# A change to a kernel

A Trainium2 kernel in raw Bass. Each change is traced through the code before it is run; then its result is given, and at the end why.

## The inputs

From the reference program:

~~~python
kernel_name = 'mk_hybrid_d1_jaxref_r8_48b586'
~~~

The reference program's inputs, by name, type and shape:

~~~text
L0_attn_a_x: float32 [8, 256, 512]
L0_attn_a_Win: float32 [64, 512]
L0_attn_a_bin: float32 [64]
L0_attn_a_ln1_w: float32 [4, 64]
L0_attn_a_ln1_b: float32 [4, 64]
L0_attn_a_phz_re: float32 [4, 64]
L0_attn_a_phz_im: float32 [4, 64]
L0_attn_a_lc_re: float32 [4, 64]
L0_attn_a_lc_im: float32 [4, 64]
L0_attn_a_sc_lin: float32 [4, 64]
L0_attn_a_ln2_w: float32 [4, 64]
L0_attn_a_ln2_b: float32 [4, 64]
L0_attn_a_W1: float32 [4, 256, 64]
L0_attn_a_b1: float32 [4, 256]
L0_attn_a_W2: float32 [4, 64, 256]
L0_attn_a_b2: float32 [4, 64]
L0_attn_a_lnl_w: float32 [64]
L0_attn_a_lnl_b: float32 [64]
L0_attn_a_Wout: float32 [512, 64]
L0_attn_a_bout: float32 [512]
L0_attn_b_Wq: float32 [4096, 512]
L0_attn_b_Wk: float32 [1024, 512]
L0_attn_b_Wv: float32 [1024, 512]
L0_attn_b_Wo: float32 [512, 4096]
L0_attn_b_q_norm_w: float32 [128]
L0_attn_b_k_norm_w: float32 [128]
L0_ffn_gate_w: float32 [1792, 512]
L0_ffn_gate_su: float32 [1792, 4]
L0_ffn_gate_sv: float32 [4, 512]
L0_ffn_up_w: float32 [1792, 512]
L0_ffn_up_su: float32 [1792, 4]
L0_ffn_up_sv: float32 [4, 512]
L0_ffn_down_w: float32 [512, 1792]
L0_ffn_down_su: float32 [512, 4]
L0_ffn_down_sv: float32 [4, 1792]
~~~

## The kernel

This version passes the check below. Parts that the changes do not touch are left out, as marked.

~~~python
from contextlib import ExitStack
import math
import numpy as np
import concourse.bass as bass
from concourse import mybir
F32 = mybir.dt.float32
F32R = mybir.dt.float32r
ALU = mybir.AluOpType
ACT = mybir.ActivationFunctionType
AX = mybir.AxisListType
P = 128
BATCH, SEQ, DM = 8, 256, 512
# ... lines 13 to 18 left out
DEPTH, DIM, DFF = 4, 64, 256
# ... lines 20 to 24 left out
GRP = HEADS // KVH
STILES = SEQ // P
SC = P + SEQ
# ... lines 28 to 49 left out
    def add(self, key, engine, us, after=(), urgent=5, takes=None, leaves=None):
        self.steps[key] = (engine, us, [a if isinstance(a[0], tuple) else (a, None) for a in after], urgent, takes, leaves)
# ... lines 52 to 94 left out
        self.place, self.before, holder = {}, {}, {}
# ... lines 96 to 137 left out
def hybrid_block(nc, x_in, win, vecs, b1, w1, w2, wout, bout, ffn_w, lr_long, lr_short, wqkv, wo, qk_w, out, weff_gu, weff_dn, weff_s, weff_q, weff_x):
    with ExitStack() as ctx:
# ... lines 140 to 148 left out
        def sem(name):
            return ctx.enter_context(nc.semaphore(name))
        pe, act, dve, pool, sp = nc.tensor, nc.scalar, nc.vector, nc.gpsimd, nc.sync
        psum = ctx.enter_context(nc.psum_tensor("psum", [P, 8, 512], F32))
# ... lines 153 to 160 left out
        low_done = sem("low_done")
# ... lines 162 to 165 left out
        vec_in, win_in, small_in, w2_in, wout_in, lr_in = (sem(n) for n in (
            "vec_in", "win_in", "small_in", "w2_in", "wout_in", "lr_in"))
        x_in_sem = [sem(f"x_in{c}") for c in range(NBLK)]
        x_tile_in = [sem(f"x_tile_in{t}") for t in range(TPB)]
        raw_in = [sem(f"raw_in{r}") for r in range(2)]
        gu_out, dn_out, gu_in, dn_in = ([sem(f"{n}{r}") for r in range(WSLOTS)] for n in ("gu_out", "dn_out", "gu_in", "dn_in"))
        kvq_in = sem("kvq_in")
        qw_in, xs_in, xs_out = [sem(f"qw_in{r}") for r in range(7)], [sem(f"xs_in{r}") for r in range(2)], sem("xs_out")
        wo_in = [sem(f"wo_in{h}") for h in range(2)]
        x_out = sem("x_out")
        const_done, zero_done, prep_dve, base_done, inv_abs, rho_in, rho_done, rot_done, tab0_dve, tabs_dve = (
            sem(n) for n in ("const_done", "zero_done", "prep_dve", "base_done", "inv_abs", "rho_in", "rho_done",
                             "rot_done", "tab0_dve", "tabs_dve"))
        fold_mm, fold_dve, fold_act, winc_done, scan0_done, lr_hi_done, lr_lo_done = (sem(n) for n in (
            "fold_mm", "fold_dve", "fold_act", "winc_done", "scan0_done", "lr_hi_done", "lr_lo_done"))
        bn_done, turn_step, ln_part, ln_act = (sem(n) for n in ("bn_done", "turn_step", "ln_part", "ln_act"))
        ln_done = [sem(f"ln_done{r}") for r in range(4)]
        inv_half = sem("inv_half")
        inv_done = [sem(f"inv_done{r}") for r in range(4)]
        stk_pe = [sem(f"stk_pe{s}") for s in range(NBLK)]
        stk_act = [sem(f"stk_act{s}") for s in range(NBLK)]
        stk_dve = [sem(f"stk_dve{s}") for s in range(NBLK)]
        stk_pool = [sem(f"stk_pool{s}") for s in range(NBLK)]
        scale_mm, aux_free, row_done, tile_mm, tile_hi = (sem(n) for n in (
            "scale_mm", "aux_free", "row_done", "tile_mm", "tile_hi"))
        w_sum, w_comb, s_out = (sem(n) for n in ("w_sum", "w_comb", "s_out"))
        gu_hi, gu_lo, dn_hi, dn_lo = (sem(n) for n in ("gu_hi", "gu_lo", "dn_hi", "dn_lo"))
        gate_mm, up_mm, dn_mm, dn_part = (sem(n) for n in ("gate_mm", "up_mm", "dn_mm", "dn_part"))
        gate_done, d_done, d_hi, d_lo, fx_done = (sem(n) for n in ("gate_done", "d_done", "d_hi", "d_lo", "fx_done"))
        copied2, prep2_dve, pair_step, prod_mm, sums2, sb_done, db_done = (sem(n) for n in (
            "copied2", "prep2_dve", "pair_step", "prod_mm", "sums2", "sb_done", "db_done"))
# ... lines 197 to 203 stand in the diff
            "pT_mm", "pT_hi", "pT_lo", "at_mm", "oT_hi", "oT_lo", "o_mm", "o_add"))
        wo_hi, wo_lo = sem("wo_hi"), sem("wo_lo")
        rel_done, kw_mask_done, alibi_done = (sem(n) for n in ("rel_done", "kw_mask_done", "alibi_done"))
        def sb1(name, shape, dt=F32):
            return place("phase1", name, shape, dt)
        win_c = sb1("win_c", [P, KC, DIM])
        vec = sb1("vec", [P, NVEC])
        vec_c = sb1("vec_c", [P, NVEC])
        b1_sb = sb1("b1_sb", [P, DEPTH, FC])
        w1_sb = sb1("w1_sb", [P, DEPTH, DFF])
        w2_c = sb1("w2_c", [P, DEPTH * FC, DIM])
        wout_sb = sb1("wout_sb", [P, DM])
        bout_sb = sb1("bout_sb", [P, DM])
        center = sb1("center", [P, P])
        center_s = sb1("center_s", [P, DEPTH, P])
        blk_mean = sb1("blk_mean", [P, NG2])
        rot = sb1("rot", [P, 2, DEPTH, SEQ])
# ... lines 221 to 237 left out
        F1["xT"] = [[sb1(f"xT{s}{part}", [P, KC, BLK], F32R) for part in "hl"] for s in range(2)]
        F1["gate"] = sb1("gate", [P, 2, BLK])
        F1["d"] = sb1("d", [P, BLK])
        F1["dT"] = [[sb1(f"dT{s}{part}", [P, BLK], F32R) for part in "hl"] for s in range(2)]
# ... lines 242 to 250 left out
        wsums, sums = stage[:, 0, 0:2 * DM], stage[:, 1, 0:2 * DM]
# ... lines 252 to 257 left out
        x_hl = [place("stack_left", f"x_part_{part}", [P, 7 * KC // 2 * P], F32R) for part in "hl"]
# ... lines 259 to 390 left out
        def ffn_steps(o):
            fill, last = 9, None
            for n in range(NBLK * IC):
                T, i = divmod(n, IC)
                made = n < IC
                if made:
                    before = [("gulo", n - 2, 0), ("dnlo", n - 2, 0)] if n >= 2 else [(("begin", 0, 0), 16.0)]
                    o.add(("fetch", n, 0), "sp", 0.7, before, 3)
                    for part in range(3):
                        chain = [("scale", n, part - 1)] if part else [("scale", n - 1, 2)] if n else []
                        o.add(("scale", n, part), "pe", 0.45 if part < 2 else 0.23, [("lr", 2, 0), ("lr", 2, 1), ("lr", 3, 0), ("lr", 3, 1),
                              ("lr", 3, 2), (("fetch", n, 0), 6.5)] + chain, 3, ("bank", 1))
                        o.add(("smul", n, part), "dve", 0.69, [("scale", n, part), (("fetch", n, 0), 6.5)], 3, None,
                              ("scale", n, part))
# ... lines 405 to 450 left out
        def projection_steps(o):
# ... lines 452 to 475 left out
                    o.add(("ahi", q, 0), "act", 2.1, [("acomb", q, 0)] + ([(("asv", q - 1, 0), 6.0)] if q else []), 6)
                    o.add(("alo", q, 0), "dve", 2.1, [("ahi", q, 0)], 6)
                    o.add(("asv", q, 0), "sp", 1.4, [("alo", q, 0)], 6)
            for j in range(8):
                o.add(("early", 0, j), "sp", 0.7, [(("early", 0, j - 1), 3.8)] if j else [
                    (("qsv", GROUPS1 - 1, 6), 6.0), (("asv", SEQS1 - 1, 0), 6.0)], 7)
            products = (1, 7, 6, 5, 2, 4, 3)
            sums = (("u2", 6, "prcopy"), ("u3", 7, None), ("c22", 5, None), ("c11", 2, None), ("u4", 5, None), ("c21", 4, None),
                    ("c12", 3, None))
            last_reader = {1: ("prcopy", 0, 0)} | {m: ("sum", 0, n) for n, m, _ in sums}
            for j, m in enumerate(products):
                o.add(("qkv", 0, m), "pe", 1.05, [(("early", 0, j + 1), 10.0)] + ([("qkv", 0, products[j - 1])] if j else [
                    (("early", 0, 0), 10.0)]), 7, ("bank", 1))
            o.add(("prcopy", 0, 0), "act", 0.45, [("qkv", 0, 1)], 7, None, ("qkv", 0, 1))
            for j, (n, m, _) in enumerate(sums):
                o.add(("sum", 0, n), "dve", 0.5, [("qkv", 0, m), ("sum", 0, sums[j - 1][0]) if j else ("prcopy", 0, 0)], 7, None,
                      ("qkv", 0, m) if last_reader[m] == ("sum", 0, n) else None)
# ... lines 493 to 502 stand in the diff
        set_up_steps(first)
        for s in range(NS):
            stack_steps(first, s)
        for T in range(NBLK):
            norm_steps(first, 1, T, [("xadd", T, j % SJ) for j in range(TPB)])
            block_steps(first, T)
            if T < NBLK - 1:
                norm_steps(first, 2, T, [("fx", T, j) for j in range(TPB)])
        ffn_steps(first)
        projection_steps(first)
        order1 = first.ordered(patient=PATIENT)
        PRODUCTS = (1, 6, 7, 5, 2, 4, 3)
        PAIRS, HALF = NBLK // 2, 2 * TPB
        def pair_steps(o, B):
            for n in range(HALF):
                j, q = n // 2 + n % 2 * TPB, n // 2
                ring = [("plo", B, q - 2)] if q > 1 else []
# ... lines 520 to 531 left out
        def second_steps(o):
            last, n_down = None, 0
            for B in range(PAIRS):
                for i in range(IC):
# ... lines 536 to 540 left out
                    then = {1: [("c11", n - 1, 0)], 6: [("u2", n - 1, 0)], 7: [("c21", n - 1, 0)], 5: [("c12", n - 1, 0)]} if n else {}
                    first_ones = [("plo", B, TPB - 1)] if i == 0 and B else []
                    then |= {2: [("p1", n, 0)], 4: [("u3", n, 0)], 3: [("c22", n, 0), ("u4", n, 0)]}
                    for m in PRODUCTS:
                        o.add(("prod", n, m), "pe", 1.37, here + first_ones + then.get(m, []) + ([last] if last else []), 5)
                        last = ("prod", n, m)
                        for name, engine, of, old in {
                                1: [("p1", "act", [], ["u2", "c11"])], 6: [("u2", "dve", ["p1"], ["u3", "u4"])],
                                7: [("u3", "dve", ["u2"], ["c22", "c21"])],
                                5: [("c22", "dve", ["u3"], ["db"]), ("u4", "dve", ["u2"], ["c12"])],
                                2: [("c11", "dve", ["p1"], ["da"]), ("sa", "act", ["c11"], [])],
                                4: [("c21", "dve", ["u3"], ["da"])],
                                3: [("c12", "dve", ["u4"], ["db"]), ("sb", "act", ["c12"], [])]}[m]:
                            o.add((name, n, 0), engine, 0.69 if engine == "dve" else 0.6, [last] + [(e, n, 0) for e in of] + (
                                [(e, n - 1, 0) for e in old] if n else []), 2)
                    o.add(("da", n, 0), "dve", 0.55, [("sa", n, 0), ("c21", n, 0)] + ([("dlo2", n_down - 1, 0)] if n_down else []), 2)
# ... lines 557 to 569 left out
        def down_step(o, m, last):
# ... lines 571 to 574 left out
            for h in range(2):
                free = []
                if i == 0:
                    n = (H // 2 + 1) * IC - 1
                    free = [("c11", n, 0), ("c21", n, 0), ("c12", n, 0)] if H % 2 else \
# ... lines 580 to 614 left out
        def wait_bank(key):
            for name, a, b in first.before.get(key, ()):
# ... lines 617 to 622 left out
                elif name == "sum":
                    pe.wait_ge(c_done, summed(a, b))
# ... lines 625 to 800 left out
        def pe_sequence(q, j):
            if q < SEQS1:
                wait_bank(("axT", q, j))
            else:
                pe.wait_ge(c_done, summed(q - 2, ("c11", "c21")[j]))
# ... lines 806 to 842 left out
        def sp_sequence(q):
            sp.wait_ge(a_dve, A_DVE["alo", q, 0 if q < SEQS1 else 2])
            for part in range(2):
                sp.dma_start(weff_x[q][:, part, :], sequence_memory(q)[2 + part].bitcast(F32)).then_inc(xs_out, 16)
# ... lines 847 to 872 left out
        def sp_phase1():
# ... lines 874 to 886 left out
            for what, a, b in order1["sp"]:
# ... lines 888 to 899 left out
                elif what == "saves":
                    sp.wait_ge(gu_lo, a + 1)
                    for part, sums in enumerate((sums_hi, sums_lo)):
                        sp.dma_start(weff_s[a - IC][:, part, :], sums.bitcast(F32)).then_inc(s_out, 16)
# ... lines 904 to 913 left out
        def pool_ln_inverse(r, h, n=1):
# ... lines 915 to 926 left out
            last = pool.tensor_tensor(ln_rstd[:, tiles], ln_var[:, tiles], mneg_half[:, 0:2 * n], ALU.pow)
# ... lines 928 to 934 left out
        def pool_weight_sums(n):
            a11, a12, a21, a22 = (wsums[:, k * DM // 2:(k + 1) * DM // 2] for k in range(4))
            s1, s2, s3, s4 = (sums[:, k * DM // 2:(k + 1) * DM // 2] for k in range(4))
# ... lines 938 to 946 left out
        def pool_phase1():
# ... lines 948 to 955 left out
            for g in range(NG2):
                rows = slice(g * DIM, (g + 1) * DIM)
                pool.memset(blk_mean[rows, g:g + 1], 1.0 / DIM).then_inc(const_done, 1)
                pool.memset(center[rows, rows], -1.0 / DIM).then_inc(const_done, 1)
# ... lines 960 to 981 left out
            for what, a, b in order1["pool"]:
                q = a % SETS
                if what == "ri":
                    pool.wait_ge(base_done, 1)
                    pool.wait_ge(const_done, 3)
                    pool.tensor_tensor(C("ri"), C("q"), mneg_half[:, 0:DEPTH], ALU.pow).then_inc(inv_abs, 1)
# ... lines 988 to 991 left out
                elif what == "rstd":
                    pool.wait_ge(stk_dve[a], ON_DVE[a]["eps", b])
                    pool.tensor_tensor(srstd[:, a, :], svar[:, a, :], mneg_half[:, 0:SJ * NG2],
                                       ALU.pow).then_inc(stk_pool[a], 1)
# ... lines 996 to 1007 left out
                elif what in ("nrm", "qsc"):
# ... lines 1009 to 1018 left out
        def act_ffn(what, a, b):
# ... lines 1020 to 1059 left out
            elif what == "shi":
# ... lines 1061 to 1066 left out
                act.activation(sums_hi, sums, ACT.Copy).then_inc(gu_hi, 1)
# ... lines 1068 to 1078 left out
        def act_phase1():
            act.dma_start(vec[DIM:P, :], vecs).then_inc(vec_in, 16)
            act.dma_start(win_c[:], win.rearrange("(k p) d -> p k d", p=P)).then_inc(win_in, 16)
            for g in range(NG2):
                rows = slice(g * DIM, (g + 1) * DIM)
                act.dma_start(w1_sb[rows, :, :], w1).then_inc(small_in, 16)
            act.dma_start(b1_sb[:], b1).then_inc(small_in, 16)
            act.dma_start(w2_c[:], w2).then_inc(w2_in, 16)
            for g in range(NG2):
                rows = slice(g * DIM, (g + 1) * DIM)
                act.dma_start(wout_sb[rows, :], wout).then_inc(wout_in, 16)
            act.dma_start(bout_sb[:], bout.partition_broadcast(P)).then_inc(wout_in, 16)
            for what, a, b in order1["act"]:
# ... lines 1092 to 1155 left out
                elif what in ("prcopy", "sqr", "vhi", "ksc"):
# ... lines 1157 to 1186 left out
        def dve_ffn(what, a, b):
# ... lines 1188 to 1199 left out
            elif what == "smul":
                part = stage[:, a % 2, b * DM:(b + 1) * DM]
                dve.wait_ge(scale_mm, 3 * a + b + 1)
                dve.wait_ge(raw_in[a % 2], 16 * (a // 2 + 1))
                dve.tensor_tensor(part, part, psum[:, spare(("scale", a, b)), :], ALU.mult).then_inc(aux_free, 1)
# ... lines 1205 to 1242 left out
            elif what == "slo":
                dve.wait_ge(gu_hi, a + 1)
                dve.tensor_tensor(sums_lo, sums, sums_hi.bitcast(F32), ALU.subtract).then_inc(gu_lo, 1)
# ... lines 1246 to 1352 left out
        def dve_phase1():
            dve.memset(long_raw, 0.0).then_inc(zero_done, 1)
            step(dve.memset(sm[:], 0.0))
            for what, a, b in order1["dve"]:
# ... lines 1357 to 1442 left out
                elif what in ("sum", "vlo", "qsc"):
# ... lines 1444 to 1522 left out
        def pe_phase1():
            pe.wait_ge(const_done, 10)
            for what, a, b in order1["pe"]:
# ... lines 1526 to 1586 left out
                elif what == "w1":
# ... lines 1588 to 1590 left out
                    for c in range(FC):
                        for g in range(NG2):
                            rows = slice(g * DIM, (g + 1) * DIM)
                            ins = pe.matmul(psum[:, bank + g, c * SW:(c + 1) * SW], w1_sb[rows, b, c * P:(c + 1) * P],
                                            buf_e[q][rows, :], start=True, stop=True)
# ... lines 1596 to 1609 left out
                elif what == "out":
# ... lines 1611 to 1613 left out
                    for g in range(NG2):
                        rows = slice(g * DIM, (g + 1) * DIM)
                        ins = pe.matmul(psum[:, bank + g, :], buf_e[q][rows, b * P:(b + 1) * P], wout_sb[rows, :],
# ... lines 1617 to 1637 left out
        xw = [sb3(f"xw_{part}", [P, 7, KC // 2, BLK], F32R) for part in "hl"]
# ... lines 1639 to 1655 left out
        dT2 = [[sb3(f"dTb{r}{part}", [P, BLK], F32R) for part in "hl"] for r in range(DRING)]
        def sb2(name, shape, dt=F32):
            return place("phase2", name, shape, dt)
        xs_first = sb2("xs0", [P, 2, 7, KC // 2, P], F32R)
        qw = [sb2(f"qw{r}", [P, 2, KC // 2, KVQ // 2], F32R) for r in range(7)]
        vv = [[sb2(f"v0_{p}", [P, STILES, HD], F32R) for p in "hl"]]
        assert cursor["phase2"] <= placed["wgu0"]
        xs = [xs_first, sb2("xs1", [P, 2, 7, KC // 2, P], F32R)]
        qt2 = sb2("qt2", [P, 2, KC // 2, KVQ // 2])
        q_parts2 = [sb2("q_parts2", [P, 2, KC // 2, KVQ // 2], F32R)]
        wo_s = [sb2(f"wo_{p}", [P, GRP, DM], F32R) for p in "hl"]
        kT_both = sb2("kT", [P, 2, SEQ], F32R)
        kT = [kT_both[:, part, :] for part in range(2)]
        assert rows_end <= placed["wo_h"] and cursor["phase2"] <= placed["xT0h"]
        cursor["phase2"] = placed["xT0h"]
        pr1, su2, su3, su4 = (sb2(n, [P, KVQ // 2]) for n in ("pr1", "su2", "su3", "su4"))
        cc = sb2("cc", [P, STILES, 2, KVQ // 2])
        assert placed["pr1"] <= placed["wS0"] and placed["wS0"] + 2 * 8 * P * 4 <= cursor["phase2"]
# ... lines 1674 to 1679 stand in the diff
        oT = [sb2(f"oT_{p}", [P, GRP, SEQ], F32R) for p in "hl"]
        biased = sb2("biased", [P, 2, SC])
        low_bias = sb2("low_bias", [P, 2, P])
        prob = sb2("prob", [P, GRP, SC])
        pT = [sb2(f"pT_{p}", [P, 2, SC], F32R) for p in "hl"]
        xf2 = [stage[:, 0, 0:2 * DM].rearrange("p (t k c) -> p t k c", t=2, k=KC), over("xf2", [P, 2, KC, P], F32, "qt2")[:]]
        xt2 = [stage[:, 1, 0:2 * DM].rearrange("p (t k c) -> p t k c", t=4, k=KC // 2),
               over("xt2", [P, 4, KC // 2, P], F32, "q_parts2")[:]]
        xn_a = stage[:, 0, 2 * DM:3 * DM]
        alibi = sb2("alibi", [P, GRP, SC])
        rel = sb2("rel", [P, SC])
        future = sb2("future", [P, SC])
        qkw = stage[:, 1, 2 * DM:2 * DM + 2]
        kw = sb2("kw", [P, 1])
        SSQ = (STILES + GRP, STILES)
        nmax = sb2("nmax", [P, GRP, STILES])
        esum = sb2("esum", [P, GRP, STILES])
        rsum = sb2("rsum", [P, GRP, STILES])
        KV, QB, WO = 4, (5, 6), 7
        PART = ((0, P), (P, SC))
# ... lines 1700 to 1712 stand in the diff
        PROJECTING = ("qkv", "prcopy", "sum", "sqr", "nrm", "ksc", "qsc", "vhi", "vlo", "kT", "kThi", "kTlo", "qT", "qThi", "qTlo")
        ATTENDING = ("sc", "bias", "exp", "rsum", "norm", "pT", "pThi", "pTlo", "at", "oThi", "oTlo", "outa", "out", "oadd")
        def besides(engine, where, u):
            g, b = divmod(u, BATCH)
            steps = []
            if where == "set0" and engine == "act" and b == 0:
                steps += [("swo", g, 0), ("swo", g, 1)]
            if where in ("set0", "sums") and engine == "pool" and b == 0:
                steps.append(("swo", g, 0 if where == "set0" else 1))
            if where in ("set0", "set1") and engine == "dve" and b == BATCH - 1 and g + 1 < KVH:
                steps += [("alibi", g + 1, hd) for hd in ((0, 1) if where == "set0" else (2, 3))]
            if where == "set1" and engine == "dve":
                if UNITS - 7 <= u < UNITS - 3:
                    steps.append(("ln", (3, STILES * (u - UNITS + 7)), STILES))
            if where in ("set0", "set1") and engine == "dve" and u == 0:
                first_tile = NT - TPB + (2 if where == "set1" else 0)
                steps.append(("ln", (2, first_tile), 2))
            if engine == "pool":
                if where == "sums" and u == 1:
                    steps.append(("inv", 2, NBLK - 1))
                if where == "set1" and u in (UNITS - 6, UNITS - 4):
                    steps.append(("inv", 3, (u - UNITS + 6) // 2))
            later_g = g + MADE_AHEAD
            if g and later_g < KVH and b in range(2, 6):
                half = 1 if where[-1] == "1" else 0
                e = 2 * (b - 2) + half if b < 5 else 6
                if where in ("set0", "set1", "sets0", "sets1") and engine in ("act", "dve", "sp") and (b < 5 or half) and \
                        (engine == "sp") == where.startswith("sets"):
                    steps.append(({"act": "qhi", "dve": "qlo", "sp": "qsv"}[engine], later_g, e))
                if where == "sums":
                    steps.append(("qcomb", later_g, b - 2))
            fresh = u + 3
            if SEQS1 <= fresh < BATCH:
                steps += {("dve", "set0"): [("arow", fresh, 0)], ("pe", "rows"): [("axT", fresh, 0)],
                          ("act", "rows"): [("aev", fresh, 0)], ("dve", "rows"): [("arow", fresh, 1)],
                          ("pe", "set1"): [("axT", fresh, 1)], ("act", "set1"): [("aev", fresh, 1)],
                          ("pool", "set1"): [("acomb", fresh, 0)]}.get((engine, where), [])
            fresh = u + 2
            if SEQS1 <= fresh < BATCH and where in ("set0", "rows", "set1") and engine in ("act", "dve"):
                steps.append(({"act": "ahi", "dve": "alo"}[engine], fresh, ("set0", "rows", "set1").index(where)))
            if SEQS1 <= fresh < BATCH and where == "sets1":
                steps.append(("asv", fresh, 0))
            if engine == "sp" and where == "set0":
# ... lines 1756 to 1764 left out
        def unit_steps(engine, u):
            for name in UNIT_STEPS[engine].split():
                if name in SUMS2:
                    step_ = ("sum", u + 1, name)
                elif name in ("set0", "set1", "sums", "rows", "sets0", "sets1"):
# ... lines 1770 to 1775 left out
                done = step_[1] == 0 and step_[0] in ("qkv", "prcopy", "sum", "sqr", "nrm", "ksc", "qsc", "vhi", "vlo")
# ... lines 1777 to 1781 left out
        for u in range(-1, UNITS - 1):
            for e in UNIT_STEPS:
                order2[e] += unit_steps(e, u)
            if u < 0:
                order2["dve"] = [("kw", 0, 0)] + order2["dve"] + [("mask", 0, 0)] + [("alibi", 0, hd) for hd in range(GRP)]
                order2["sp"] += [("lx", 2, 0)]
        LAST_UNIT = {
            "pe": "sc0 fxT0 fxT4 sc1 sc2 sc3 fxT5 fxT1 pT0 pT1 fxT6 fxT2 at0 pT2 pT3 fxT7 fxT3 at1 outa0 out0 outa1 "
                   "out1",
            "act": "fev0 fev4 fhi0 fhi4 exp0 exp1 fev5 fev1 exp2 fhi1 fhi5 pThi0 pThi1 exp3 fev6 phi0 fhi6 fev2 oThi0 "
                   "pThi2 fhi2 pThi3 phi1 fev7 fev3 fhi7 oThi1 fhi3 phi2 phi3",
            "dve": "frow0 frow4 bias0 frow5 frow1 bias1 flo4 flo0 rsum0 bias2 rsum1 frow6 frow2 rsum2 bias3 flo5 pTlo0 "
                   "flo1 rsum3 pTlo1 frow7 frow3 plo0 flo6 pTlo2 flo2 pTlo3 oTlo0 plo1 oTlo1 flo3 flo7 plo2 oadd0 plo3 "
                   "oadd1",
            "pool": "pcomb0 norm0 norm1 norm2 pcomb1 norm3 pcomb2 pcomb3",
# ... lines 1797 to 1808 left out
        def summed(n, name):
            return len(SUMS2) * n + SUMS2.index(name) + 1
        def squared(n, m):
            return len(SQUARES2) * n + SQUARES2.index(m) + 1
# ... lines 1813 to 1815 left out
        def wait_spare(e):
            n = wo_bank.index(e)
            if n:
                what, a, b = wo_bank[n - 1]
                if what == "qkv":
                    pe.wait_ge(c_done, summed(a, "u2"))
                else:
                    pe.wait_ge(o_add, STILES * a + 2)
        def load_products(n):
# ... lines 1825 to 1827 left out
            for part, cols_ in ((slice(0, 4 * P), slice(0, 4 * P)), (slice(4 * P, 6 * P), slice(6 * P, 8 * P))):
                sp.dma_start(wA[r][:, :, part].bitcast(F32), weff_gu[i][:, :, cols_]).then_inc(gu_in[r], 16)
# ... lines 1830 to 1849 left out
        OPERANDS = {1: (wA, 0, 0), 2: (wA, 1, 1), 4: (wA, 2, 6), 5: (wS, 0, 3), 6: (wS, 1, 4), 7: (wS, 2, 5), 3: (wS, 3, 2)}
# ... lines 1851 to 1853 left out
        SUM2 = counts(k for k in order3["dve"] if k[0] in ("u2", "u3", "u4", "c11", "c22", "c21", "c12"))
# ... lines 1855 to 1867 left out
        def over_projections(engine, B):
            if B == 0:
                engine.wait_ge(qkv_mm, len(PRODUCTS2) * UNITS)
                engine.wait_ge(c_done, len(SUMS2) * UNITS)
# ... lines 1872 to 1874 left out
                engine.wait_ge(qT_mm, STILES * UNITS)
# ... lines 1876 to 1999 left out
            src = stage[:, half, 0:GRP // 2 * DM].rearrange("p (h n) -> p h n", n=DM)
            return src, wo_s[0][:, hs, :], wo_s[1][:, hs, :]
        def q_heads(t):
            return cc[:, t, :, HD:].rearrange("p a (h d) -> p a h d", h=GRP // 2)
        def q_scaled(t):
            r = rr[:, SSQ[t]:SSQ[t] + GRP].rearrange("p (a h o) -> p a h o", a=2, o=1)
            return q_heads(t), r.broadcast_to([P, 2, GRP // 2, HD])
        def act_projection(what, a, b):
            if what == "prcopy":
                act.wait_ge(qkv_mm, multiplied(a, 1))
                if a:
                    act.wait_ge(c_done, summed(a - 1, "c11"))
                act.activation(pr1[:], region2(a, 1), ACT.Copy).then_inc(p1_done, 1)
            elif what == "sqr":
                name, tile, half, first_place = {5: ("c22", 1, 1, 0), 2: ("c11", 0, 0, 2), 4: ("c21", 1, 0, 0),
                                                 3: ("c12", 0, 1, 3)}[b]
                act.wait_ge(c_done, summed(a, name))
# ... lines 2017 to 2023 stand in the diff
                    ins = act.activation(squares[:, first_place + hd, :], cc[:, tile, half, (hd + 1) * HD:(hd + 2) * HD],
                                         ACT.Square, accum_out=ss[:, n:n + 1])
                if half == 0:
                    ins = act.activation(squares[:, first_place + 2, :], cc[:, tile, 0, 0:HD], ACT.Square,
                                         accum_out=ss[:, tile:tile + 1])
                ins.then_inc(sq_done, 1)
            elif what == "vhi":
                act.wait_ge(c_done, summed(a, "c12"))
                if a >= 2:
# ... lines 2033 to 2039 stand in the diff
        def act_phase2():
            for what, a, b in order2["act"]:
                if what in ("fev", "fhi", "phi"):
                    act_pair(what, a, b)
                elif what == "swo":
                    act.wait_ge(wo_in[b], 16 * (a + 1))
                    if a:
                        act.wait_ge(o_mm, STILES * BATCH * a)
                    src, hi, lo = split_wo_parts(b)
                    act.activation(hi, src, ACT.Copy).then_inc(wo_hi, 1)
                elif what in ("aev", "ahi"):
                    act_sequence(what, a, b)
                elif what in ("prcopy", "sqr", "vhi", "ksc"):
                    act_projection(what, a, b)
                elif what == "qhi":
                    act_group(a, b)
                elif what == "kThi":
# ... lines 2057 to 2062 left out
                elif what == "qThi":
                    act.wait_ge(qT_mm, STILES * (a + 1) - b)
                    if a:
                        act.wait_ge(sc_mm, GRP * a)
                    act.activation(qT[0][:, :, b * P:(b + 1) * P], psum[:, QB[b], :].rearrange("p (h c) -> p h c", h=GRP),
                                   ACT.Copy).then_inc(qT_hi, 1)
                elif what == "exp":
                    n = GRP * a + b
                    for nth, t in enumerate(TILE_ORDER):
                        lo, hi = PART[t]
                        act.wait_ge(biased_done, STILES * n + nth + 1)
                        if a and nth == 0:
                            act.wait_ge(pT_mm, n - GRP + 1)
                            act.wait_ge(rsum_done, n - GRP + 1)
                        act.activation(prob[:, b, lo:hi], biased[:, b % 2, lo:hi], ACT.Exp, bias=nmax[:, b, t:t + 1],
                                       scale=-1.0, accum_out=esum[:, b, t:t + 1]).then_inc(exp_done, 1)
                elif what == "pThi":
                    n = GRP * a + b
                    act.wait_ge(pT_mm, n + 1)
                    if n >= 2:
                        act.wait_ge(at_mm, n // 2)
                    act.activation(pT[0][:, b % 2, :], psum[:, b, 0:SC], ACT.Copy).then_inc(pT_hi, 1)
                elif what == "oThi":
                    act.wait_ge(at_mm, 2 * a + b + 1)
                    if a and b == 0:
                        act.wait_ge(o_mm, STILES * a)
                    act.activation(oT[0][:, 2 * b:2 * b + 2, :], psum[:, 2 * b, :].rearrange("p (h c) -> p h c", h=2),
                                   ACT.Copy).then_inc(oT_hi, 1)
# ... lines 2091 to 2107 stand in the diff
                if what == "pcomb":
                    pool_pair(what, a, b)
                elif what == "inv":
                    pool_ln_inverse(a, 2 * b, 2)
                elif what == "swo":
                    src, hi, lo = split_wo_parts(b)
                    pool.wait_ge(wo_hi, 2 * a + b + 1)
                    pool.tensor_tensor(lo, src, hi.bitcast(F32), ALU.subtract).then_inc(wo_lo, 1)
                elif what == "rel":
                    pool.iota(rel[:, 0:P], [[1, P]], base=0, channel_multiplier=-1,
                              allow_small_or_imprecise_dtypes=True).then_inc(rel_done, 1)
                    pool.iota(rel[:, P:], [[1, SEQ]], base=-P, channel_multiplier=-1,
                              allow_small_or_imprecise_dtypes=True).then_inc(rel_done, 1)
                elif what == "acomb":
                    pool_sequence(a)
                elif what == "qcomb":
                    pool_group(a, b)
                elif what in ("nrm", "qsc"):
# ... lines 2126 to 2131 left out
                        pool.tensor_scalar(prob[:, b, lo:hi], prob[:, b, lo:hi], rsum[:, b, t:t + 1], 1.0, ALU.mult,
                                           ALU.mult).then_inc(prob_done, 1)
        def dve_projection(what, a, b):
            if what == "sum" and b == "u2":
                dve.wait_ge(qkv_mm, multiplied(a, 6))
                dve.wait_ge(p1_done, a + 1)
                if a:
                    dve.wait_ge(c_done, summed(a - 1, "u4"))
                dve.tensor_tensor(su2[:], pr1[:], region2(a, 6), ALU.add).then_inc(c_done, 1)
            elif what == "sum" and b == "u3":
                dve.wait_ge(qkv_mm, multiplied(a, 7))
                dve.wait_ge(c_done, summed(a, "u2"))
                dve.tensor_tensor(su3[:], su2[:], region2(a, 7), ALU.add).then_inc(c_done, 1)
            elif what == "sum" and b == "c22":
                dve.wait_ge(qkv_mm, multiplied(a, 5))
                dve.wait_ge(c_done, summed(a, "u3"))
                if a:
# ... lines 2149 to 2154 stand in the diff
                dve.wait_ge(c_done, summed(a, "u2"))
                dve.tensor_tensor(su4[:], su2[:], region2(a, 5), ALU.add).then_inc(c_done, 1)
            elif what == "sum" and b == "c11":
                dve.wait_ge(qkv_mm, multiplied(a, 2))
                dve.tensor_tensor(cc[:, 0, 0, :], pr1[:], region2(a, 2), ALU.add).then_inc(c_done, 1)
            elif what == "sum" and b == "c21":
                dve.wait_ge(qkv_mm, multiplied(a, 4))
                dve.tensor_tensor(cc[:, 1, 0, :], su3[:], region2(a, 4), ALU.add).then_inc(c_done, 1)
            elif what == "sum":
                dve.wait_ge(qkv_mm, multiplied(a, 3))
                dve.wait_ge(c_done, summed(a, "u4"))
                dve.tensor_tensor(cc[:, 0, 1, :], su4[:], region2(a, 3), ALU.add).then_inc(c_done, 1)
            elif what == "vlo":
# ... lines 2168 to 2176 stand in the diff
                if what in ("frow", "flo", "plo"):
                    dve_pair(what, a, b)
                elif what == "ln":
                    dve_ln(a[0], a[1], b)
                elif what in ("arow", "alo"):
                    dve_sequence(what, a, b)
                elif what == "qlo":
                    dve_group(a, b)
                elif what == "kw":
                    dve.wait_ge(small_in, 16 * 4)
                    dve.scalar_tensor_tensor(out=kw[:], in0=qkw[:, 0:1], scalar=math.sqrt(HD), in1=qkw[:, 1:2],
                                             op0=ALU.mult, op1=ALU.mult).then_inc(kw_mask_done, 1)
                elif what == "mask":
                    dve.wait_ge(rel_done, 2)
                    dve.tensor_scalar(future[:], rel[:], 0.0, NEG_INF, ALU.is_gt, ALU.mult).then_inc(kw_mask_done, 1)
                elif what == "alibi":
                    dve.wait_ge(kw_mask_done, 2)
                    if a:
                        dve.wait_ge(biased_done, STILES * (GRP * (a * BATCH - 1) + b + 1))
                    dve.scalar_tensor_tensor(out=alibi[:, b, :], in0=rel[:], scalar=SLOPES[a * GRP + b], in1=future[:],
                                             op0=ALU.mult, op1=ALU.add).then_inc(alibi_done, 1)
                elif what in ("sum", "vlo", "qsc"):
                    dve_projection(what, a, b)
                elif what == "kTlo":
                    dve.wait_ge(kT_hi, a + 1)
                    if a == 0:
                        dve.wait_ge(kw_mask_done, 1)
                    dve.scalar_tensor_tensor(out=kT[1], in0=psum[:, KV, 0:SEQ], scalar=kw[:], in1=kT[0].bitcast(F32),
                                             op0=ALU.mult, op1=ALU.subtract).then_inc(kT_lo, 1)
                elif what == "qTlo":
                    dve.wait_ge(qT_hi, STILES * (a + 1) - b)
                    c_ = slice(b * P, (b + 1) * P)
                    dve.tensor_tensor(qT[1][:, :, c_], psum[:, QB[b], :].rearrange("p (h c) -> p h c", h=GRP),
                                      qT[0][:, :, c_].bitcast(F32), ALU.subtract).then_inc(qT_lo, 1)
                elif what == "bias":
                    n = GRP * a + b
                    dve.wait_ge(sc_mm, n + 1)
                    dve.wait_ge(alibi_done, GRP * (a // BATCH) + b + 1)
                    if n >= 2:
# ... lines 2216 to 2226 stand in the diff
                    dve.wait_ge(exp_done, STILES * (n + 1))
                    if a:
                        dve.wait_ge(prob_done, STILES * (n - GRP + 1))
                    dve.reciprocal(rsum[:, b, :], esum[:, b, :]).then_inc(rsum_done, 1)
                elif what == "pTlo":
                    dve.wait_ge(pT_hi, GRP * a + b + 1)
                    dve.tensor_tensor(pT[1][:, b % 2, :], psum[:, b, 0:SC], pT[0][:, b % 2, :].bitcast(F32),
                                      ALU.subtract).then_inc(pT_lo, 1)
                elif what == "oTlo":
                    hs = slice(2 * b, 2 * b + 2)
                    dve.wait_ge(oT_hi, 2 * a + b + 1)
                    dve.tensor_tensor(oT[1][:, hs, :], psum[:, 2 * b, :].rearrange("p (h c) -> p h c", h=2),
                                      oT[0][:, hs, :].bitcast(F32), ALU.subtract).then_inc(oT_lo, 1)
                elif what == "oadd":
                    tile = (a % BATCH) * STILES + b
                    dve.wait_ge(o_mm, STILES * a + b + 1)
                    dve.tensor_tensor(x[:, tile, :], x[:, tile, :], psum[:, (1, WO)[b], :], ALU.add).then_inc(o_add, 1)
        def pe_projection(a, b):
            g, batch = divmod(a, BATCH)
            j = PRODUCTS2.index(b)
            rows, set_ = OPERANDS2[b]
# ... lines 2248 to 2258 left out
            elif b == 7:
                pe.wait_ge(qT_lo, STILES * a)
            elif b == 5:
                pe.wait_ge(qT_lo, STILES * a - 1)
            elif b == 2:
                pe.wait_ge(p1_done, a + 1)
            elif b == 4:
                pe.wait_ge(c_done, summed(a, "u3"))
            elif b == 3:
                pe.wait_ge(c_done, summed(a, "u4"))
            x_, w_ = xs[a % 2], qw[j]
            mm3(region2(a, b), [((x_[:, 0, rows, k, :], x_[:, 1, rows, k, :]), (w_[:, 0, k, :], w_[:, 1, k, :]))
                             for k in range(KC // 2)]).then_inc(qkv_mm, 1)
        def pe_phase2():
            for what, a, b in order2["pe"]:
                if what == "fxT":
                    pe_pair(what, a, b)
                elif what == "axT":
                    pe_sequence(a, b)
                elif what == "qkv":
                    pe_projection(a, b)
                elif what == "kT":
                    pe.wait_ge(k_sc, a + 1)
                    if SEQS1 <= a + 2 < BATCH:
                        pe.wait_ge(a_act, A_ACT["aev", a + 2, 0])
                    pe.wait_ge(c_done, summed(a, "c11"))
                    for t in range(STILES):
# ... lines 2286 to 2295 stand in the diff
                elif what == "sc":
                    n = GRP * a + b
                    pe.wait_ge(kT_lo, a + 1)
                    pe.wait_ge(qT_lo, STILES * (a + 1))
                    if a:
                        if b == 0:
                            pe.wait_ge(oT_lo, 2 * a - 1)
                        elif b == 1:
                            pe.wait_ge(o_add, STILES * a - 1)
                        elif b == 2:
                            pe.wait_ge(oT_lo, 2 * a)
                        else:
                            pe.wait_ge(pT_lo, GRP * a)
                    mm3(psum[:, b, P:SC], [((qT[0][:, b, P:SEQ], qT[1][:, b, P:SEQ]), (kT[0], kT[1]))])
                    apart = psum[:, b, :].rearrange("p (n c) -> p n c", c=P)[:, 0:SC // P + 1:SC // P, :]
                    pe.matmul(apart, qT[0][:, b, 0:P], kT_both[:, :, 0:P], start=True, stop=False)
                    pe.matmul(psum[:, b, 0:P], qT[1][:, b, 0:P], kT[0][:, 0:P], start=False, stop=True).then_inc(sc_mm, 1)
                elif what == "pT":
                    n = GRP * a + b
                    pe.wait_ge(prob_done, STILES * (n + 1))
                    for k in range(SC // P):
# ... lines 2317 to 2359 left out
        pe.wait_ge(c_done, len(SUMS2))
# ... lines 2361 to 2396 left out
        def act_phase3():
            for what, a, b in order3["act"]:
# ... lines 2399 to 2409 left out
                elif what == "sb":
                    act.wait_ge(sums2, SUM2["c12", a, 0])
# ... lines 2412 to 2422 left out
        def dve_phase3():
            for what, a, b in order3["dve"]:
# ... lines 2425 to 2435 left out
                elif what == "u3":
                    dve.wait_ge(prod_mm, made(a, 7))
                    dve.wait_ge(sums2, SUM2["u2", a, 0])
                    if a:
                        dve.wait_ge(sums2, SUM2["c22", a - 1, 0])
                        dve.wait_ge(sums2, SUM2["c21", a - 1, 0])
# ... lines 2442 to 2448 left out
                elif what == "u4":
                    dve.wait_ge(prod_mm, made(a, 5))
                    dve.wait_ge(sums2, SUM2["u2", a, 0])
                    if a:
                        dve.wait_ge(sums2, SUM2["c12", a - 1, 0])
# ... lines 2454 to 2460 left out
                elif what == "c21":
# ... lines 2462 to 2466 left out
                elif what == "c12":
# ... lines 2468 to 2472 left out
                elif what == "da":
                    dve.wait_ge(gate_done, N1 + a + 1)
                    dve.wait_ge(sums2, SUM2["c21", a, 0])
# ... lines 2476 to 2498 left out
        def pe_phase3():
            for what, a, b in order3["pe"]:
                if what == "fxT":
                    pe_pair(what, a, b)
                elif what == "prod":
                    n, m = a, b
                    B, i = divmod(n, IC)
                    w, part, moving = OPERANDS[m]
# ... lines 2507 to 2517 left out
                    elif m == 7 and n:
                        pe.wait_ge(sums2, SUM2["c21", n - 1, 0])
                    elif m == 5 and n:
                        pe.wait_ge(sums2, SUM2["c12", n - 1, 0])
# ... lines 2522 to 2529 left out
                    for k in range(KC // 2):
                        c_ = slice((2 * part + k) * P, (2 * part + k + 1) * P)
                        pairs.append(((w[n % 2][:, 0, c_], w[n % 2][:, 1, c_]), (xw[0][:, moving, k, :], xw[1][:, moving, k, :])))
                    mm3(region(n, m), pairs).then_inc(prod_mm, 1)
                elif what == "down":
                    H, i = divmod(a, IC)
                    dT, wd = dT2[a % DRING], wD[a % WSLOTS]
                    if b == 0:
                        pe.wait_ge(d_lo, N1 + a + 1)
                        pe.wait_ge(dn_in[a % WSLOTS], GU_IN[a % WSLOTS] + 16 * (a // WSLOTS + 1))
                        if i == 0 and H % 2:
                            n = (H // 2 + 1) * IC
                            pe.wait_ge(sums2, SUM2["c11", n - 1, 0])
                            pe.wait_ge(sums2, SUM2["c21", n - 1, 0])
                            pe.wait_ge(sums2, SUM2["c12", n - 1, 0])
# ... lines 2545 to 2602 left out
~~~

## The check

Each version is built for the chip and then run in the instruction-level simulator with its race detector on. The run must end, and the outputs must be finite and agree with the reference within bounds. A version can fail by a data race, a semaphore race, a deadlock, NaN or inf, wrong values, a read of memory that it has not written, or a refusal by the build. The simulator fills memory that was never written with NaN and refuses most reads of bytes that still belong to an earlier tile.

## Change 1, to the kernel above

~~~diff
--- before.py
+++ after.py
@@ -197,7 +197,7 @@
         a_dve, a_tile, a_act, a_comb = (sem(n) for n in ("a_dve", "a_tile", "a_act", "a_comb"))
         qkv_mm, p1_done, c_done, sq_done, r_part, r_done, v_hi, v_lo, k_sc, kT_mm, kT_hi, kT_lo = (sem(n) for n in (
             "qkv_mm", "p1_done", "c_done", "sq_done", "r_part", "r_done", "v_hi", "v_lo", "k_sc", "kT_mm", "kT_hi", "kT_lo"))
-        q_sc0, q_sc1, qT_mm, qT_hi, qT_lo = (sem(n) for n in ("q_sc0", "q_sc1", "qT_mm", "qT_hi", "qT_lo"))
+        q_sc1, qT_mm, qT_hi, qT_lo = (sem(n) for n in ("q_sc1", "qT_mm", "qT_hi", "qT_lo"))
         sc_mm, biased_done, exp_done, rsum_done, prob_done = (sem(n) for n in (
             "sc_mm", "biased_done", "exp_done", "rsum_done", "prob_done"))
         pT_mm, pT_hi, pT_lo, at_mm, oT_hi, oT_lo, o_mm, o_add = (sem(n) for n in (
@@ -493,10 +493,9 @@
             for j, (m, n) in enumerate(((5, "c22"), (2, "c11"), (4, "c21"), (3, "c12"))):
                 o.add(("sqr", 0, m), "act", 0.95, [("sum", 0, n)] + ([("sqr", 0, (5, 2, 4)[j - 1])] if j else []), 7)
             o.add(("nrm", 0, 1), "pool", 1.65, [("sqr", 0, 4)], 7)
-            o.add(("nrm", 0, 0), "pool", 1.3, [("sqr", 0, 3), ("nrm", 0, 1)], 7)
+            o.add(("nrm", 0, 0), "pool", 1.7, [("sqr", 0, 3), ("qsc", 0, 1)], 7)
             o.add(("ksc", 0, 0), "act", 0.5, [("nrm", 0, 1)], 7)
-            o.add(("qsc", 0, 1), "pool", 1.05, [("nrm", 0, 0)], 7)
-            o.add(("qsc", 0, 0), "dve", 0.65, [("nrm", 0, 0)], 7)
+            o.add(("qsc", 0, 1), "pool", 1.05, [("nrm", 0, 1)], 7)
             o.add(("vhi", 0, 0), "act", 0.4, [("sum", 0, "c12")], 7)
             o.add(("vlo", 0, 0), "dve", 0.42, [("vhi", 0, 0)], 7)
         first = Steps({"bank": 2, "early": 2, "row": 2}, {"early": EARLY})
@@ -1674,6 +1673,7 @@
         squares = sb2("squares", [P, 5, HD])
         ss = sb2("ss", [P, STILES + STILES * GRP])
         rr = sb2("rr", [P, STILES + STILES * GRP])
+        q_neg, q_root = sb2("q_neg", [P, GRP]), sb2("q_root", [P, GRP])
         assert cursor["phase2"] <= placed["xT1h"]
         qT = [sb2(f"qT_{p}", [P, GRP, SEQ], F32R) for p in "hl"]
         vv.append([sb2(f"v1_{p}", [P, STILES, HD], F32R) for p in "hl"])
@@ -1700,13 +1700,13 @@
         TILE_ORDER = (1, 0)
         SQUARES2 = (5, 2, 4, 3)
         UNIT_STEPS = {
-            "pe": "sc0 sc1 sc2 sc3 qkv1 qkv7 qkv6 pT0 pT1 qkv5 qkv2 qkv4 at0 qkv3 rows pT2 pT3 outa0 at1 set1 outa1 kT0 qT1 qT0 "
+            "pe": "sc0 sc1 sc2 sc3 qkv1 qkv7 qkv6 pT0 pT1 qkv5 qkv2 qkv4 at0 qkv3 rows pT2 pT3 outa0 at1 set1 qT0 outa1 kT0 qT1 "
                   "out0 out1",
             "dve": "bias0 bias1 rsum0 bias2 rsum1 bias3 u2 pTlo0 u3 pTlo1 c22 c11 rsum2 rsum3 u4 c21 set0 oTlo0 c12 rows pTlo2 "
-                   "pTlo3 qsc0 oTlo1 set1 vlo0 qTlo1 qTlo0 kTlo0 oadd0 oadd1",
-            "act": "set0 exp0 exp1 exp2 prcopy0 pThi0 pThi1 exp3 sqr5 sqr2 oThi0 sqr4 rows pThi2 pThi3 sqr3 ksc0 oThi1 vhi0 set1 qThi1 "
-                   "kThi0 qThi0",
-            "pool": "set0 norm0 norm1 sums norm2 norm3 nrm1 nrm0 qsc1 set1",
+                   "pTlo3 oTlo1 qTlo0 set1 vlo0 kTlo0 qTlo1 oadd0 oadd1",
+            "act": "set0 exp0 exp1 exp2 prcopy0 pThi0 pThi1 exp3 sqr5 sqr2 oThi0 sqr4 rows pThi2 pThi3 sqr3 ksc0 oThi1 qThi0 vhi0 set1 "
+                   "kThi0 qThi1",
+            "pool": "set0 norm0 norm1 sums norm2 norm3 nrm1 qsc1 nrm0 set1",
             "sp": "sets0 set0 sets1",
         }
         SUMS2 = ("u2", "u3", "c22", "c11", "u4", "c21", "c12")
@@ -2017,7 +2017,7 @@
                 if b in (4, 3):
                     act.wait_ge(sq_done, squared(a, 2))
                 elif a:
-                    act.wait_ge(r_done, 2 * a)
+                    act.wait_ge(r_done, 3 * a)
                     act.wait_ge(sq_done, squared(a - 1, 3))
                 for hd in range(GRP // 2):
                     n = SSQ[tile] + half * GRP // 2 + hd
@@ -2033,7 +2033,7 @@
                     act.wait_ge(at_mm, 2 * (a - 1))
                 act.activation(vv[a % 2][0][:], cc[:, :, 1, 0:HD], ACT.Copy).then_inc(v_hi, 1)
             elif what == "ksc":
-                act.wait_ge(r_done, 2 * a + 1)
+                act.wait_ge(r_done, 3 * a + 1)
                 for t in range(STILES):
                     ins = act.activation(cc[:, t, 0, 0:HD], cc[:, t, 0, 0:HD], ACT.Copy, scale=rr[:, t:t + 1])
                 ins.then_inc(k_sc, 1)
@@ -2091,17 +2091,21 @@
         def pool_projection(what, a, b):
             if what == "nrm":
                 part = slice(0, SSQ[0]) if b else slice(SSQ[0], SSQ[0] + GRP)
-                n = 2 * a + 1 - b
                 pool.wait_ge(sq_done, squared(a, 4 if b else 3))
-                if a:
+                if a and b:
                     pool.wait_ge(k_sc, a)
-                    pool.wait_ge(q_sc0, a)
                 pool.tensor_scalar(ss[:, part], ss[:, part], 1.0, HD * RMS_EPS, ALU.mult, ALU.add).then_inc(r_part, 1)
-                pool.wait_ge(r_part, n + 1)
+                pool.wait_ge(r_part, 3 * a + 2 - b)
                 pool.tensor_tensor(rr[:, part], ss[:, part], mneg_half[:, 0:part.stop - part.start],
-                                   ALU.pow).then_inc(r_done, 1)
+                                   ALU.pow).then_inc(r_done if b else r_part, 1)
+                if b == 0:
+                    if a:
+                        pool.wait_ge(biased_done, STILES * GRP * a)
+                    pool.wait_ge(r_part, 3 * a + 3)
+                    pool.tensor_tensor(q_root[:], ss[:, part], rr[:, part], ALU.mult).then_inc(r_done, 1)
+                    pool.tensor_scalar(q_neg[:], rr[:, part], -1.0, 1.0, ALU.mult, ALU.mult).then_inc(r_done, 1)
             elif what == "qsc" and b == 1:
-                pool.wait_ge(r_done, 2 * a + 1)
+                pool.wait_ge(r_done, 3 * a + 1)
                 pool.tensor_tensor(q_heads(1), *q_scaled(1), ALU.mult).then_inc(q_sc1, 1)
         def pool_phase2():
             for what, a, b in order2["pool"]:
@@ -2149,6 +2153,7 @@
                     dve.wait_ge(qT_mm, STILES * a)
                     dve.wait_ge(kT_mm, a)
                     dve.wait_ge(v_lo, a)
+                    dve.wait_ge(sq_done, squared(a - 1, 3))
                 dve.tensor_tensor(cc[:, 1, 1, :], su3[:], region2(a, 5), ALU.add).then_inc(c_done, 1)
             elif what == "sum" and b == "u4":
                 dve.wait_ge(qkv_mm, multiplied(a, 5))
@@ -2168,9 +2173,6 @@
                 v = vv[a % 2]
                 dve.wait_ge(v_hi, a + 1)
                 dve.tensor_tensor(v[1][:], cc[:, :, 1, 0:HD], v[0][:].bitcast(F32), ALU.subtract).then_inc(v_lo, 1)
-            elif what == "qsc" and b == 0:
-                dve.wait_ge(r_done, 2 * a + 2)
-                dve.tensor_tensor(q_heads(0), *q_scaled(0), ALU.mult).then_inc(q_sc0, 1)
         def dve_phase2():
             n_alibi = 0
             for what, a, b in order2["dve"]:
@@ -2216,11 +2218,14 @@
                         dve.wait_ge(exp_done, STILES * (n - 1))
                     if n >= 2:
                         dve.wait_ge(biased_done, STILES * (n - 1))
-                    dve.tensor_tensor(low_bias[:, b % 2, :], psum[:, b, SC:SC + P], alibi[:, b, 0:P], ALU.add).then_inc(low_done, 1)
+                    if b == 0:
+                        dve.wait_ge(r_done, 3 * a + 3)
+                    dve.scalar_tensor_tensor(out=low_bias[:, b % 2, :], in0=alibi[:, b, 0:P], scalar=q_root[:, b:b + 1],
+                                             in1=psum[:, b, SC:SC + P], op0=ALU.mult, op1=ALU.add).then_inc(low_done, 1)
                     dve.tensor_tensor_reduce(biased[:, b % 2, P:SC], psum[:, b, P:SC], alibi[:, b, P:SC], -1.0, 3e38,
                                              ALU.add, ALU.min, nmax[:, b, 1:2]).then_inc(biased_done, 1)
                     dve.wait_ge(low_done, n + 1)
-                    dve.tensor_tensor_reduce(biased[:, b % 2, 0:P], psum[:, b, 0:P], low_bias[:, b % 2, :], -1.0, 3e38,
+                    dve.tensor_tensor_reduce(biased[:, b % 2, 0:P], psum[:, b, 0:P], low_bias[:, b % 2, :], q_neg[:, b:b + 1], 3e38,
                                              ALU.add, ALU.min, nmax[:, b, 0:1]).then_inc(biased_done, 1)
                 elif what == "rsum":
                     n = GRP * a + b
@@ -2286,10 +2291,11 @@
                         ins = pe.transpose(psum[:, KV, t * P:(t + 1) * P], cc[:, t, 0, 0:HD], ident[:])
                     ins.then_inc(kT_mm, 1)
                 elif what == "qT":
-                    pe.wait_ge(q_sc1 if b else q_sc0, a + 1)
+                    if b:
+                        pe.wait_ge(q_sc1, a + 1)
                     if b == 0 and SEQS1 <= a + 2 < BATCH:
                         pe.wait_ge(a_act, A_ACT["aev", a + 2, 1])
-                    pe.wait_ge(c_done, summed(a, "c12" if b else "c21"))
+                    pe.wait_ge(c_done, summed(a, "c12"))
                     for hd in range(GRP):
                         ins = pe.transpose(psum[:, QB[b], hd * P:(hd + 1) * P], q_heads(b)[:, hd // 2, hd % 2, :], ident[:])
                     ins.then_inc(qT_mm, 1)
~~~

### Trace

1. The hunks in order.
 - Semaphore `q_sc0` is removed.
 - Phase-1 steps: `nrm 0 0` now follows `qsc 0 1`, and the DVE step `qsc 0 0` is gone.
 - Two SBUF tiles `q_neg` and `q_root`, [128, 4], come after `rr`.
 - `UNIT_STEPS`: PE runs `qT0` before `outa1 kT0 qT1`. DVE runs `qTlo0` before `set1` and `qTlo1` last. Act runs `qThi0 vhi0 set1 kThi0 qThi1`. Pool runs `nrm1 qsc1 nrm0`.
 - `sqr` waits `r_done` 3a, and `ksc` waits 3a+1.
 - `pool_projection` counts three per unit on both `r_part` and `r_done`, and writes `q_root` and `q_neg`.
 - `c22` gains a wait on `sq_done`.
 - DVE `qsc` for tile 0 is removed.
 - The bias of tile 0 uses `q_root` and `q_neg`.
 - PE `qT` for b=0 loses its scaling wait, and both b values wait for `c12`.

2. Is the arithmetic for tile 0 kept? Let s be the unscaled score and r = `ss**-0.5`. `q_root` = ss·r = 1/r and `q_neg` = -r. `low_bias` = alibi/r + low part. The reduce then forms (s + low_bias)·(-r) = -(r·s + alibi), with a min, as the old -1.0 did. The columns are `slice(SSQ[0], SSQ[0]+GRP)` = 6..9. `sqr` fills column SSQ[0] + half·2 + hd, which is head order, and `q_heads` has the same order. Partitions are tile-0 query rows on both sides. The values agree.

3. Are the new operands legal? `scalar_tensor_tensor` has one PSUM tensor input (`psum[:, b, SC:SC+P]`) and a [P,1] SBUF fp32 scalar. The reduce has one PSUM input and a [P,1] scale. Pool touches only SBUF in the new lines. No PSUM rule is broken. How the builder takes a pointer as the reduce's scale is not shown.

4. Space: the tiles add 32 + 32 bytes per partition, before the assert against `xT1h`. The growth is small and no sum is needed.

5. Pool counts, a=0.
 - `nrm1`: r_part 1, wait 1, r_done 1.
 - `qsc1`: wait r_done 1.
 - `nrm0`: r_part 2, wait 2; `rr` write gives r_part 3, wait 3; `q_root` gives r_done 2, `q_neg` gives r_done 3.

 At a=5 the same steps give r_part 16, 17, 18 and r_done 16, 17, 18, against waits 3·5+1, 3·5+2 and 3·5+3. Each Pool read of a Pool result stands behind its wait. `q_neg` reads `rr` after r_part 3a+3, and `q_root` reads it too. The counts close.

6. Is `q_root` overwritten while bias still reads it? Pool waits `biased_done` ≥ `STILES * GRP * a` = 8a, which is all bias steps of units 0..a-1. The new values are read after `dve.wait_ge(r_done, 3 * a + 3)`. For the next `ss` columns, `sqr5` waits r_done 3a, after the previous `q_root` read. Both directions close.

7. Does `cc` stay guarded? `c22` of unit a waits for `qT_mm` 2a, `kT_mm` a, `v_lo` a and the new `sq_done` squared(a-1, 3) = 4a. Previously `sqr3` was implied by `q_sc0`; the new wait replaces that. `qsc1` is covered by `qT1` waiting on `q_sc1`. This closes.

8. PE now issues `qT0` first and `qT1` second, so `qT_mm` reaches 2a+1 after `qT0` and 2a+2 after `qT1`. Who consumes these counts? Act: `act.wait_ge(qT_mm, STILES * (a + 1) - b)`, untouched. So `qThi0` waits 2a+2 (both transposes) and `qThi1` waits 2a+1. Act runs `qThi0` first, so no early read of PSUM follows; the wait is only stricter than needed. Likewise `qTlo0` waits `qT_hi` 2a+2, meaning both copies. The old counts suited the old order, tile 1 first.

9. Does the stricter wait close a cycle? The unit of these steps: `sc` of unit u opens the iteration and needs `qT_lo` 2(u+1), while `qT` and `qThi` stand after `sc` and `exp` in their queues. They can only serve a = u+1.
 Act's queue in that iteration: `... oThi1 qThi0 vhi0 set1 kThi0 qThi1`.
 PE's queue: `... at1 set1 qT0 outa1 kT0 qT1`.

10. The PE wait on `qT0`: `if b == 0 and SEQS1 <= a + 2 < BATCH: pe.wait_ge(a_act, A_ACT["aev", a + 2, 1])`. With a = u+1 this names sequence u+3. In `besides`, `fresh = u + 3` and `("act", "set1"): [("aev", fresh, 1)]`. The step that PE awaits is therefore in Act's `set1` of the same iteration.

11. In the old order Act had `set1 qThi1 kThi0 qThi0`, so the `aev` ran before any `qThi`. In the new order `qThi0` is ahead of `set1`. The chain is:
 - Act is held at `qThi0` for `qT_mm` ≥ 2a+2;
 - PE is held at `qT0` for `a_act` to count `aev(a+2, 1)`;
 - that `aev` is behind `qThi0` in Act's queue.

 The Trainium skill (the PSUM page) gives ScalarE as strict FIFO, and the semaphore wait stops its stream. Even if `qThi0` waited only 2a+1, `qT0` itself would still be needed, so the cycle does not depend on step 8.

12. Can a different increment satisfy `qT_mm`? Before this iteration it stands at 2a, and only `qT` steps increment it in the printed lines. Can `a_act` be reached otherwise? `A_ACT` is a per-step count whose construction is left out; other increments on Act come from `act_sequence` in the same queue. Between the start of the iteration and `qThi0`, only those placed before it run (`ahi` in `set0` and `rows`, `aev(fresh, 0)` in `rows`). A count named for `aev(fresh, 1)` lies after them.

13. Does the guard ever hold? The value of `SEQS1` is left out. The branches for `q >= SEQS1` in `pe_sequence` and `besides` exist for sequences made in phase 2, and `pe_sequence` uses q-2 there. For any SEQS1 from 2 to 7 some iteration u = SEQS1-3 meets it. `qT` and `qThi` are not in the filtered list of steps done in phase 1, so they are present.

14. Remaining places: DVE `qTlo0` before `set1` waits both `qThi`, which also sit behind the stuck Act. For units beyond BATCH the guard is off and nothing else visible blocks. The last unit's bias reads `q_root` later than `qT_mm`; what phase 3 lays over those bytes is left out. Such an access would come long after the stall.

15. Weighing: values, counts and buffer guards hold. The new order on Act against PE's bank guard is circular on every schedule, as soon as one sequence is made in phase 2. The forecast is a deadlock early in phase 2, with Act at `qThi0` and PE at `qT0`.

Verdict before the run: it deadlocks (chance of passing: 4 in 100).

### Result

The version deadlocked.

~~~text
DeadlockException: Deadlock detected!
simulate(): machine quiescent with 23 timeline(s) still parked — deadlock:
  core 0 I-10206: parked on SemWait { wait: SyncWait { sync_type: semaphore, id: 234, ant_name: Some("qT_mm"), wait_mode: sem_ge_imm, wait_value: Some(10), wait_reg: None }, receive_overhead_ns: 4 }
  core 0 I-15601: parked on SemWait { wait: SyncWait { sync_type: semaphore, id: 235, ant_name: Some("qT_hi"), wait_mode: sem_ge_imm, wait_value: Some(10), wait_reg: None }, receive_overhead_ns: 7 }
  core 0 I-22190: parked on SemWait { wait: SyncWait { sync_type: semaphore, id: 219, ant_name: Some("a_act"), wait_mode: sem_ge_imm, wait_value: Some(20), wait_reg: None }, receive_overhead_ns: 12 }
  core 0 I-7578: parked on SemWait { wait: SyncWait { sync_type: semaphore, id: 217, ant_name: Some("a_dve"), wait_mode: sem_ge_imm, wait_value: Some(25), wait_reg: None }, receive_overhead_ns: 0 }
  core 0 I-8105: parked on SemWait { wait: SyncWait { sync_type: semaphore, id: 219, ant_name: Some("a_act"), wait_mode: sem_ge_imm, wait_value: Some(20), wait_reg: None }, receive_overhead_ns: 35 }
[cut]
~~~

## Trying a fix

Steps 10 and 11 found this cycle. `qT_mm` 10 is `qThi0` at a=4; `a_act` 20 is likely `qT0` waiting for `aev` of sequence 6. Act's `set1` must precede `qThi0`. Step 8's old-order counts at `qThi` and `qTlo` are mended too. The message is cut.

~~~diff
--- before.py
+++ after.py
@@ -1705,5 +1705,5 @@
             "dve": "bias0 bias1 rsum0 bias2 rsum1 bias3 u2 pTlo0 u3 pTlo1 c22 c11 rsum2 rsum3 u4 c21 set0 oTlo0 c12 rows pTlo2 "
                    "pTlo3 oTlo1 qTlo0 set1 vlo0 kTlo0 qTlo1 oadd0 oadd1",
-            "act": "set0 exp0 exp1 exp2 prcopy0 pThi0 pThi1 exp3 sqr5 sqr2 oThi0 sqr4 rows pThi2 pThi3 sqr3 ksc0 oThi1 qThi0 vhi0 set1 "
+            "act": "set0 exp0 exp1 exp2 prcopy0 pThi0 pThi1 exp3 sqr5 sqr2 oThi0 sqr4 rows pThi2 pThi3 sqr3 ksc0 oThi1 set1 qThi0 vhi0 "
                    "kThi0 qThi1",
             "pool": "set0 norm0 norm1 sums norm2 norm3 nrm1 qsc1 nrm0 set1",
@@ -2062,5 +2062,5 @@
                     act.activation(kT[0], psum[:, KV, 0:SEQ], ACT.Copy, scale=kw[:]).then_inc(kT_hi, 1)
                 elif what == "qThi":
-                    act.wait_ge(qT_mm, STILES * (a + 1) - b)
+                    act.wait_ge(qT_mm, STILES * a + b + 1)
                     if a:
                         act.wait_ge(sc_mm, GRP * a)
@@ -2207,5 +2207,5 @@
                                              op0=ALU.mult, op1=ALU.subtract).then_inc(kT_lo, 1)
                 elif what == "qTlo":
-                    dve.wait_ge(qT_hi, STILES * (a + 1) - b)
+                    dve.wait_ge(qT_hi, STILES * a + b + 1)
                     c_ = slice(b * P, (b + 1) * P)
                     dve.tensor_tensor(qT[1][:, :, c_], psum[:, QB[b], :].rearrange("p (h c) -> p h c", h=GRP),
~~~

Act now runs `aev` before `qThi0`, and PE's `set1`, which feeds it, stands before `qT0`, so the chain has an end. The mended counts name tile 0 first on both semaphores. PE's `sc` still waits for both `qT_lo` counts. The risk lies in left-out waits of `act_sequence` and `act_group`, in the pointer scale of the reduce, or in bytes that phase 3 lays over `q_root` and `q_neg`. Chance of passing: 77 in 100.

The patched version passed the check.

The run confirms that the reordered Act line ends the stall and that the new counts hold in the simulator; the patched version was not run on a chip. It cures the fault and keeps the change, but `qThi0` and `vhi0` now stand behind `set1`. The counts were not run alone. `pe.wait_ge(qT_lo, STILES * a - 1)` still carries the old tile order, harmlessly, behind the fuller wait of `sc`.

## Why change 1 failed

The deciding rule is the code's queue order: a wait holds back everything behind it on its own engine. The Trainium skill's PSUM page adds that ScalarE's queue is strict FIFO. The same guard on `qT0` stands in the kernel before the change, where Act's `set1` preceded both `qThi` steps, so the awaited `aev` could always run. A chip would hang too, since no other increment frees either engine.

The trace in hindsight. The forecast was right, and steps 9 to 11 decided it. One detail of step 1 is false and changes nothing: DVE's `qTlo1` is not last, since `oadd0 oadd1` follow it. Step 13 left `SEQS1` open; the result suggests that the first guarded unit is a = 4, with sequence 6. Step 12 rested on `act_sequence` and the construction of `A_ACT`, both left out. The patched version keeps the `q_root` and `q_neg` lines, so its pass settles for the simulator step 3's doubt about a pointer as the reduce's scale and step 14's doubt about what phase 3 lays over those bytes.

To carry over. When a per-engine issue list is reordered, expand placeholders such as `set1` into their steps and check that no wait now precedes, on its own queue, a step that its producer on another engine is waiting for, directly or through further engines.
